# Filling the gap between the two channel halves (partitions 48–63) in the output projection, its weights and its residual tiles

A Trainium2 kernel in Tile, reviewed for correctness before it was run.

## The reference

~~~python
import numpy as np
import jax
import jax.numpy as jnp
def _softmax(x, axis=-1):
    return jax.nn.softmax(x, axis=axis)
def _gelu(x):
    return jax.nn.gelu(x, approximate=True)
def _silu(x):
    return jax.nn.silu(x)
def _sigmoid(x):
    return jax.nn.sigmoid(x)
def _layernorm(x, axis=-1, eps=1e-5):
    m = jnp.mean(x, axis=axis, keepdims=True)
    v = jnp.var(x, axis=axis, keepdims=True)
    return (x - m) / jnp.sqrt(v + eps)
def _scatter_add(tgt, idx, src, axis=0):
    return tgt.at[idx].add(src)
def _segment_sum(src, seg, n):
    return jax.ops.segment_sum(src, seg, n)
kernel_name = 'mk_conv_preact_d2_conv_nchw48_42d280'
def setup_inputs(seed: int = 0):
    np.random.seed(seed)
    _w = jnp.asarray
    def _rec_inputs():
        import jax
        import jax.numpy as jnp
        _gk = jax.random.key(seed)
        x = -0.0005963 + 1.001 * jax.random.normal(jax.random.fold_in(_gk, 1), (1, 48, 256, 256), jnp.float32)
        return x
    x = _rec_inputs()
    def _L0_conv_setup():
        import jax, jax.numpy as jnp
        import numpy as np
        KSIZE, STRIDE, PAD = (4, 4, 4)
        NUM_HEADS = 8
        DIM = 48
        EPS = 1e-12
        def _patch_idx(h, w):
            oh = (h + 2 * PAD - KSIZE) // STRIDE + 1
            ow = (w + 2 * PAD - KSIZE) // STRIDE + 1
            ri = jnp.arange(oh)[:, None] * STRIDE + jnp.arange(KSIZE)[None, :]
            ci = jnp.arange(ow)[:, None] * STRIDE + jnp.arange(KSIZE)[None, :]
            return (oh, ow, ri, ci)
        def unfold(x):
            b, c, h, w = x.shape
            xp = jnp.pad(x, ((0, 0), (0, 0), (PAD, PAD), (PAD, PAD)))
            oh, ow, ri, ci = _patch_idx(h, w)
            p = xp[:, :, ri[:, None, :, None], ci[None, :, None, :]]
            p = p.transpose(0, 1, 4, 5, 2, 3)
            return p.reshape(b, c * KSIZE * KSIZE, oh * ow)
        def fold(cols, h, w):
            b, ckk, n = cols.shape
            c = ckk // (KSIZE * KSIZE)
            oh, ow, ri, ci = _patch_idx(h, w)
            p = cols.reshape(b, c, KSIZE, KSIZE, oh, ow).transpose(0, 1, 4, 5, 2, 3)
            y = jnp.zeros((b, c, h + 2 * PAD, w + 2 * PAD), cols.dtype)
            y = y.at[:, :, ri[:, None, :, None], ci[None, :, None, :]].add(p)
            return y[:, :, PAD:PAD + h, PAD:PAD + w]
        def dwconv3x3(x, w):
            return jax.lax.conv_general_dilated(x, w, window_strides=(1, 1), padding=[(1, 1), (1, 1)], dimension_numbers=('NCHW', 'OIHW', 'NCHW'), feature_group_count=x.shape[1])
        def _l2norm(x):
            nrm = jnp.sqrt(jnp.sum(x * x, axis=-2, keepdims=True))
            return x / jnp.maximum(nrm, EPS)
        key = jax.random.key(seed)
        ks = jax.random.split(key, 4)
        x = jax.random.normal(ks[0], (1, DIM, 256, 256), jnp.float32)
        w_qkv = jax.random.normal(ks[1], (3 * DIM, DIM), jnp.float32) * 0.05
        w_dw = jax.random.normal(ks[2], (3 * DIM, 1, 3, 3), jnp.float32) * 0.05
        temperature = jnp.ones((NUM_HEADS, 1, 1), jnp.float32)
        w_proj = jax.random.normal(ks[3], (DIM, DIM), jnp.float32) * 0.05
        return {'x': x, 'w_qkv': w_qkv, 'w_dw': w_dw, 'temperature': temperature, 'w_proj': w_proj}
    _L0_conv_all = _L0_conv_setup()
    _L0_conv_in = {k: v for k, v in _L0_conv_all.items() if k in ('w_qkv', 'w_dw', 'temperature', 'w_proj', )}
    del _L0_conv_all
    def _L1_conv_setup():
        import jax, jax.numpy as jnp
        import numpy as np
        key = jax.random.key(seed)
        k1, k2, k3, k4 = jax.random.split(key, 4)
        B, C, H, W = (4, 48, 512, 512)
        T, ws = (3, 64)
        Ws = jax.random.normal(k2, (T, ws, ws), jnp.float32) / np.sqrt(ws)
        Hs = jax.random.normal(k3, (T, ws, ws), jnp.float32) / np.sqrt(ws)
        Cs = jax.random.normal(k4, (T, C, C), jnp.float32) / np.sqrt(C)
        x = jax.random.normal(k1, (B, C, H, W), jnp.float32)
        return {'x': x, 'Ws': Ws, 'Hs': Hs, 'Cs': Cs, 'window_size': ws}
    _L1_conv_all = _L1_conv_setup()
    _L1_conv_in = {k: v for k, v in _L1_conv_all.items() if k in ('Ws', 'Hs', 'Cs', )}
    del _L1_conv_all
    return {
        "x": x,
        "L0_conv_w_qkv": _L0_conv_in["w_qkv"],
        "L0_conv_w_dw": _L0_conv_in["w_dw"],
        "L0_conv_temperature": _L0_conv_in["temperature"],
        "L0_conv_w_proj": _L0_conv_in["w_proj"],
        "L1_conv_Ws": _L1_conv_in["Ws"],
        "L1_conv_Hs": _L1_conv_in["Hs"],
        "L1_conv_Cs": _L1_conv_in["Cs"],
    }
def reference(x, L0_conv_w_qkv, L0_conv_w_dw, L0_conv_temperature, L0_conv_w_proj, L1_conv_Ws, L1_conv_Hs, L1_conv_Cs):
    import jax
    import jax.numpy as jnp
    def _L0_conv_ref(x, w_qkv, w_dw, temperature, w_proj):
        import jax, jax.numpy as jnp
        import numpy as np
        KSIZE, STRIDE, PAD = (4, 4, 4)
        NUM_HEADS = 8
        DIM = 48
        EPS = 1e-12
        def _patch_idx(h, w):
            oh = (h + 2 * PAD - KSIZE) // STRIDE + 1
            ow = (w + 2 * PAD - KSIZE) // STRIDE + 1
            ri = jnp.arange(oh)[:, None] * STRIDE + jnp.arange(KSIZE)[None, :]
            ci = jnp.arange(ow)[:, None] * STRIDE + jnp.arange(KSIZE)[None, :]
            return (oh, ow, ri, ci)
        def unfold(x):
            b, c, h, w = x.shape
            xp = jnp.pad(x, ((0, 0), (0, 0), (PAD, PAD), (PAD, PAD)))
            oh, ow, ri, ci = _patch_idx(h, w)
            p = xp[:, :, ri[:, None, :, None], ci[None, :, None, :]]
            p = p.transpose(0, 1, 4, 5, 2, 3)
            return p.reshape(b, c * KSIZE * KSIZE, oh * ow)
        def fold(cols, h, w):
            b, ckk, n = cols.shape
            c = ckk // (KSIZE * KSIZE)
            oh, ow, ri, ci = _patch_idx(h, w)
            p = cols.reshape(b, c, KSIZE, KSIZE, oh, ow).transpose(0, 1, 4, 5, 2, 3)
            y = jnp.zeros((b, c, h + 2 * PAD, w + 2 * PAD), cols.dtype)
            y = y.at[:, :, ri[:, None, :, None], ci[None, :, None, :]].add(p)
            return y[:, :, PAD:PAD + h, PAD:PAD + w]
        def dwconv3x3(x, w):
            return jax.lax.conv_general_dilated(x, w, window_strides=(1, 1), padding=[(1, 1), (1, 1)], dimension_numbers=('NCHW', 'OIHW', 'NCHW'), feature_group_count=x.shape[1])
        def _l2norm(x):
            nrm = jnp.sqrt(jnp.sum(x * x, axis=-2, keepdims=True))
            return x / jnp.maximum(nrm, EPS)
        b, c, h, w = x.shape
        qkv = jnp.einsum('bchw,oc->bohw', x, w_qkv)
        qkv = dwconv3x3(qkv, w_dw)
        q, k, v = jnp.split(qkv, 3, axis=1)
        def heads(t):
            u = unfold(t)
            return u.reshape(b, NUM_HEADS, u.shape[1] // NUM_HEADS, u.shape[2])
        q, k, v = (heads(q), heads(k), heads(v))
        q = _l2norm(q)
        k = _l2norm(k)
        attn = jnp.einsum('bhcn,bhcm->bhnm', q, k) * temperature
        attn = jax.nn.softmax(attn, axis=-1)
        out = jnp.einsum('bhcn,bhnm->bhcm', v, attn)
        out = out.reshape(b, -1, out.shape[-1])
        out = fold(out, h, w)
        out = jnp.einsum('bchw,oc->bohw', out, w_proj)
        return out
    def _L1_conv_ref(x, Ws, Hs, Cs, window_size):
        import jax, jax.numpy as jnp
        import numpy as np
        B, C, H, W = x.shape
        ws = window_size
        xb = x.reshape(B, C, H // ws, ws, W // ws, ws)
        out = jnp.einsum('bcphqw,twW,thH,tcC->bCpHqW', xb, Ws, Hs, Cs)
        return out.reshape(B, C, H, W)
    def _gn(v, G=16, eps=1e-5):
        B_, C_, H_, W_ = v.shape
        g = v.reshape(B_, G, C_ // G, H_, W_)
        m = jnp.mean(g, axis=(2, 3, 4), keepdims=True)
        s = jnp.var(g, axis=(2, 3, 4), keepdims=True)
        return ((g - m) / jnp.sqrt(s + eps)).reshape(v.shape)
    def _ln_c(v, eps=1e-6):
        m = jnp.mean(v, axis=1, keepdims=True)
        s = jnp.var(v, axis=1, keepdims=True)
        return (v - m) / jnp.sqrt(s + eps)
    def _ln_t(v, eps=1e-5):
        m = jnp.mean(v, axis=-1, keepdims=True)
        s = jnp.var(v, axis=-1, keepdims=True)
        return (v - m) / jnp.sqrt(s + eps)
    def _to_tokens(v):
        B_, C_, H_, W_ = v.shape
        return v.reshape(B_, C_, H_ * W_).transpose(0, 2, 1)
    def _from_tokens(t, like):
        B_, C_, H_, W_ = like.shape
        return t.transpose(0, 2, 1).reshape(B_, C_, H_, W_)
    x = x + _L0_conv_ref(_gn(x), L0_conv_w_qkv, L0_conv_w_dw, L0_conv_temperature, L0_conv_w_proj)
    x = x + _L1_conv_ref(_gn(x), L1_conv_Ws, L1_conv_Hs, L1_conv_Cs, 64)
    return x
~~~

## The kernel before

This version read memory that it had not written, or went out of bounds:

~~~text
RuntimeError: Attempt to read data for psum tensor pps_50544 (id: 3043) accessed memory that's potentially conflicting with
  - pt_50492 (line 517, id: 3041)
  - pt_50501 (line 517, id: 3042)
~~~

~~~python
from contextlib import ExitStack
import concourse.bass as bass
import concourse.tile as tile
from concourse import mybir
from concourse._compat import with_exitstack
from concourse.masks import make_identity
F32 = mybir.dt.float32
F32R = mybir.dt.float32r
AF = mybir.ActivationFunctionType
ALU = mybir.AluOpType
AX = mybir.AxisListType
PSUM = bass.MemoryType.PSUM
DRAM = bass.MemoryType.DRAM
C = 48
H = W = 256
HALF = H // 2
P2 = 2 * C
KS = 4
KK = KS * KS
NH = 8
HD = C * KK // NH
NT = (H // KS) * (W // KS)
NBORDER = (H // KS + 2) * (W // KS + 2) - NT
EPS = 1e-5
TMAX = 60.0
CH = 7
CR = 9
HC = 3 * C // NH
NP1 = CH * HC
PX = W // KS
H0 = 2
M0 = H0 * HC
M1 = (NH - H0) * HC
GROUPS = [(0, H0), (H0, NH)]
NOT = 3
TP = 256
T3 = 3
WS = 64
@with_exitstack
def conv_preact_kernel(
    ctx: ExitStack,
    tc: tile.TileContext,
    x: bass.AP,
    w_qkvT: bass.AP,
    w_dw: bass.AP,
    temp: bass.AP,
    w_projT: bass.AP,
    Ws: bass.AP,
    Hs: bass.AP,
    Cs: bass.AP,
    gmat: bass.AP,
    hmat: bass.AP,
    chead: bass.AP,
    out: bass.AP,
):
    nc = tc.nc
    xc = x.rearrange("b c y x -> (b c) y x")
    oc = out.rearrange("b c y x -> (b c) y x")
    const = ctx.enter_context(tc.tile_pool(name="const", bufs=1))
    dram = ctx.enter_context(tc.tile_pool(name="dram", bufs=1, space=DRAM))
    TR = 2 * CR * KS + (CH - 1) * CR * KS
    CN = CR * PX
    t1 = [dram.tile([(h1 - h0) * HC, TR, W + 2], F32, name=f"t1_{h0}") for h0, h1 in GROUPS]
    qkv = [dram.tile([3, CH, HC * KK, CN + PX], F32, name=f"qkv{h}") for h in range(NH)]
    os_ = dram.tile([NT // TP, C * KK, TP], F32, name="os_")
    x1s = dram.tile([C, H, W], F32, name="x1s")
    ident = const.tile([128, 128], F32, name="ident")
    make_identity(nc, ident)
    ones = const.tile([C, 128], F32, name="ones")
    nc.vector.memset(ones, 1.0)
    gm = const.tile([P2, P2], F32, name="gm")
    nc.scalar.dma_start(out=gm, in_=gmat)
    wq = const.tile([P2, 2 * M0], F32, name="wq")
    nc.vector.memset(wq, 0.0)
    wr = const.tile([64 + C, M1], F32, name="wr")
    wp = const.tile([64 + C, C], F32, name="wp")
    for s in range(2):
        r = slice(s * C, (s + 1) * C)
        for h in range(NH if s == 0 else H0):
            o = s * M0 + h * HC if h < H0 else (h - H0) * HC
            nc.scalar.dma_start(
                out=(wq[r] if h < H0 else wr[0:C])[:, o : o + HC].rearrange("c (z e) -> c z e", z=3),
                in_=w_qkvT.rearrange("c (z h e) -> h c z e", z=3, h=NH)[h],
            )
        nc.scalar.dma_start(out=wp[s * 64 : s * 64 + C], in_=w_projT)
    dwt = const.tile([NP1, NH, 9], F32, name="dwt")
    dws = w_dw.rearrange("(z h e) i a b -> z e h (i a b)", z=3, h=NH)
    for z in range(3):
        for j in range(CH):
            p = j * HC + z * 6
            nc.sync.dma_start(out=dwt[p : p + 6], in_=dws[z])
    tb = const.tile([1, NH], F32, name="tb")
    nc.scalar.dma_start(out=tb, in_=temp.rearrange("h a b -> (a b) h"))
    tabs = const.tile([1, 2], F32, name="tabs")
    nc.vector.tensor_reduce(tabs[:, 0:1], tb, AX.X, ALU.max)
    nc.vector.tensor_reduce(tabs[:, 1:2], tb, AX.X, ALU.min, negate=True)
    tlarge = const.tile([1, 1], F32, name="tlarge")
    nc.vector.tensor_reduce(tlarge, tabs, AX.X, ALU.max)
    large = const.tile([1, 1], mybir.dt.int32, name="large")
    nc.vector.tensor_single_scalar(large, tlarge, TMAX, ALU.is_gt)
    nmx = const.tile([128, NH * NT // 128], F32, name="nmx")
    nc.vector.memset(nmx, 0.0)
    mean0 = const.tile([P2, 1], F32, name="mean0")
    rstd0 = const.tile([P2, 1], F32, name="rstd0")
    mean1 = const.tile([64 + C, 1], F32, name="mean1")
    rstd1 = const.tile([64 + C, 1], F32, name="rstd1")
    bias = const.tile([128, 2], F32, name="bias")
    same = const.tile([NP1, NP1], F32, name="same")
    nmul = const.tile([NP1, NH], F32, name="nmul")
    nadd = const.tile([NP1, 1], F32, name="nadd")
    def group_stats(st, g, mean, rstd, pool, pspool, parts):
        n = g.shape[0]
        mv = pool.tile([n, 2], F32, name="mv")
        nc.vector.bn_aggr(mv, st.rearrange("p n s -> p (n s)"))
        def over_group(v):
            ps = pspool.tile([n, 1], F32, name="pm", tag="pstat")
            for i, r in enumerate(parts):
                nc.tensor.matmul(ps, lhsT=g[r], rhs=v[r], start=(i == 0), stop=(i == len(parts) - 1))
            return ps
        pm = over_group(mv[:, 0:1])
        nc.vector.tensor_copy(mean, pm)
        d = pool.tile([n, 1], F32, name="gsd")
        nc.vector.tensor_sub(d, mv[:, 0:1], mean)
        e = pool.tile([n, 1], F32, name="gse")
        nc.vector.scalar_tensor_tensor(e, d, d, mv[:, 1:2], ALU.mult, ALU.add)
        pv = over_group(e)
        f = pool.tile([n, 1], F32, name="gsf")
        nc.vector.tensor_scalar_add(f, pv, EPS)
        nc.scalar.activation(f, f, AF.Sqrt)
        nc.vector.reciprocal(rstd, f)
    def pointwise(ps, dst, xs, on_vector=False):
        nc.tensor.matmul(ps[: 2 * M0], lhsT=wq, rhs=xs.rearrange("p a b -> p (a b)"), start=True, stop=True)
        src = ps[: 2 * M0].rearrange("p (a b) -> p a b", a=2)
        dst = dst[:, :, 1 : W + 1]
        if on_vector:
            nc.vector.tensor_scalar_add(dst, src, bias[: 2 * M0, 0:1])
        else:
            nc.scalar.activation(dst, src, AF.Identity, bias=bias[: 2 * M0, 0:1])
    def both_halves(t, y, n, base=0):
        return [t[:, base + s * HALF + y : base + s * HALF + y + n, :] for s in range(2)]
    class Strip:
        def __init__(self, j):
            self.j = j
        def load(self):
            self.xs = cv.tile([64 + C, 2, W], F32, name="xs", bufs=3)
            for s, rows in enumerate(both_halves(xc, 2 * self.j, 2)):
                nc.sync.dma_start(out=self.xs[s * 64 : s * 64 + C], in_=rows)
        def run(self, ps):
            self.ot = ots[self.j % len(ots)]
            for s in range(2):
                r = slice(s * 64, s * 64 + C)
                nc.tensor.matmul(
                    ps[:M1, s, :], lhsT=wr[r], rhs=self.xs[r].rearrange("p a b -> p (a b)"), start=True, stop=True
                )
            nc.scalar.activation(
                self.ot[:, :, 1 : W + 1],
                ps[:M1].rearrange("p s (a b) -> p (s a) b", a=2),
                AF.Identity,
                bias=bias[:M1, 1:2],
            )
        def store(self):
            for s, rows in enumerate(both_halves(t1[1], 2 * self.j, 2, base=1)):
                nc.sync.dma_start(out=rows, in_=self.ot[:, 2 * s : 2 * s + 2, :])
    class Depthwise:
        def __init__(self, h, r, pool=None):
            self.h, self.r = h, r
            self.pool, self.bufs = (pool, 4) if pool else (cv, 1)
        def load(self, engs=None):
            g = [i for i, (h0, h1) in enumerate(GROUPS) if h0 <= self.h < h1][0]
            c0 = (self.h - GROUPS[g][0]) * HC
            self.pad = self.pool.tile([NP1, KS + 2, W + 2], F32, name="pad", bufs=2 * self.bufs)
            rows = t1[g][c0 : c0 + HC, self.r * KS : self.r * KS + CH * CR * KS, :]
            rows = rows.rearrange("c (j y) x -> j c y x", j=CH)[:, :, : KS + 2, :]
            if engs:
                for j in range(CH):
                    engs[j % len(engs)].dma_start(out=self.pad[j * HC : (j + 1) * HC], in_=rows[j])
            else:
                nc.sync.dma_start(out=self.pad, in_=rows)
        def first(self):
            self.acc = self.pool.tile([NP1, KS, W], F32, name="acc", bufs=2)
            nc.scalar.mul(self.acc, self.pad[:, 0:KS, 0:W], dwt[:, self.h, 0:1])
        def taps_on_tensor(self, diag, ps):
            for i in range(2):
                for tap in range(9):
                    dy, dx = divmod(tap, 3)
                    y = dy + 2 * i
                    nc.tensor.matmul(
                        ps[:, i, :],
                        lhsT=diag[:, tap, :],
                        rhs=self.pad[:, y : y + 2, dx : dx + W],
                        start=(tap == 0),
                        stop=(tap == 8),
                    )
            self.acc = ps.rearrange("p i (a x) -> p (i a) x", a=2)
        def tap(self, tap):
            dy, dx = divmod(tap, 3)
            nc.vector.scalar_tensor_tensor(
                self.acc,
                self.pad[:, dy : dy + KS, dx : dx + W],
                dwt[:, self.h, tap : tap + 1],
                self.acc,
                ALU.mult,
                ALU.add,
            )
        def square(self):
            self.sq = self.pool.tile([NP1, KS, W], F32, name="sq", tag="t4" if self.bufs == 1 else "sq", bufs=self.bufs)
            nc.scalar.activation(self.sq, self.acc, AF.Square)
        def reduce(self):
            self.ss = self.pool.tile([NP1, PX], F32, name="ss", bufs=self.bufs)
            nc.vector.tensor_reduce(self.ss, self.sq.rearrange("p a (x b) -> p x a b", b=KS), AX.XY, ALU.add)
        def norm(self):
            self.pn = one.tile([NP1, PX], F32, name="pn", tag="one")
            nc.tensor.matmul(self.pn, lhsT=same, rhs=self.ss, start=True, stop=True)
        def root(self, on_scalar=False):
            n = self.pool.tile([NP1, PX], F32, name="n", bufs=2)
            nc.vector.tensor_scalar_max(n, self.pn, 1e-24)
            y = self.pool.tile([NP1, PX], F32, name="y", bufs=2)
            if on_scalar:
                nc.scalar.activation(n, n, AF.Sqrt)
                nc.vector.reciprocal(y, n)
                nc.vector.tensor_scalar(y, y, nmul[:, self.h : self.h + 1], nadd, ALU.mult, ALU.add)
                self.y = y
                return
            nc.vector.tensor_scalar(
                y.bitcast(mybir.dt.int32), n.bitcast(mybir.dt.int32), -0.5, 1597463007.0, ALU.mult, ALU.add
            )
            z = self.pool.tile([NP1, PX], F32, name="z", bufs=self.bufs)
            for _ in range(3):
                nc.vector.tensor_mul(z, y, y)
                nc.vector.scalar_tensor_tensor(z, z, -0.5, n, ALU.mult, ALU.mult)
                nc.vector.scalar_tensor_tensor(y, z, 1.5, y, ALU.add, ALU.mult)
            nc.vector.tensor_scalar(y, y, nmul[:, self.h : self.h + 1], nadd, ALU.mult, ALU.add)
            self.y = y
        def scale(self):
            self.o = self.pool.tile([NP1, KK, PX], F32, name="o", bufs=self.bufs)
            nc.vector.tensor_tensor(
                self.o.rearrange("p (a b) x -> p a b x", a=KS),
                self.acc.rearrange("p a (x b) -> p a b x", b=KS),
                self.y.rearrange("p (u v x) -> p u v x", u=1, v=1).to_broadcast([NP1, KS, KS, PX]),
                ALU.mult,
            )
        def high(self):
            self.oh = self.pool.tile([NP1, KK, PX], F32R, name="oh", bufs=self.bufs)
            nc.scalar.copy(self.oh, self.o)
        def low(self, eng=nc.vector):
            self.ol = self.pool.tile([NP1, KK, PX], F32R, name="ol", tag="t4", bufs=self.bufs)
            eng.tensor_sub(self.ol, self.o, self.oh.bitcast(F32))
        def store(self, parts=(0, 1, 2), eng=nc.gpsimd):
            px = slice(self.r * PX, (self.r + 1) * PX)
            for i in parts:
                eng.dma_start(
                    out=qkv[self.h][i].rearrange("j (c k) n -> (j c) k n", k=KK)[:, :, px],
                    in_=self.o if i == 2 else (self.ol if i else self.oh).bitcast(F32),
                )
    NB = NT // 128
    G = 2
    NM = NT // 512
    def load(to, src, n0, n1, eng=nc.sync):
        n = n0
        while n < n1:
            j = min(n // CN, CH - 1)
            m = min(n1, (j + 1) * CN if j < CH - 1 else NT)
            eng.dma_start(out=to[:, n - n0 : m - n0], in_=src[j, :, n - j * CN : m - j * CN])
            n = m
    def load_keys(kt, h, m, eng=nc.sync):
        col = m * 512, (m + 1) * 512
        k0, k1 = (qkv[h][i, :, HD : 2 * HD] for i in range(2))
        to = kt.bitcast(F32)
        load(to[0:HD, 0, :], k0, *col, eng)
        load(to[HD:128, 0, :], k1[:, 0:32], *col, eng)
        load(to[0:64, 1, :], k1[:, 32:], *col, eng)
        load(to[64:128, 1, :], k1[:, 32:], *col, eng)
    def load_queries(qt, h, g):
        col = g * 256, (g + 1) * 256
        to = qt.bitcast(F32)
        for i in range(2):
            qi = qkv[h][i, :, 0:HD]
            load(to[0:HD, i, :], qi, *col)
            load(to[HD:128, i, :], qi[:, 0:32], *col)
            load(to[i * 64 : (i + 1) * 64, 2, :], qi[:, 32:], *col)
    def logits(ps, qt, kts, q0, j):
        for i in range(2):
            for r in range(3):
                nc.tensor.matmul(
                    ps[:, i, :],
                    lhsT=qt[:, r, q0 : q0 + 128],
                    rhs=kts[2 * j + i][:, r // 2, :],
                    start=(r == 0),
                    stop=(r == 2),
                )
    def depthwise_all(h):
        rows = [Depthwise(h, r) for r in range(CR + 1)]
        rows[0].load()
        for i, d in enumerate(rows):
            if i < CR:
                rows[i + 1].load()
            d.first()
            for t in range(1, 9):
                d.tap(t)
            for f in (d.square, d.reduce, d.norm, d.root, d.scale, d.high, d.low, d.store):
                f()
    def depthwise_first():
        with tc.tile_pool(name="dg", bufs=1) as dg, tc.tile_pool(name="dps", bufs=3, space=PSUM) as dps:
            diag = dg.tile([NP1, 9, NP1], F32, name="diag")
            for t in range(9):
                nc.gpsimd.tensor_scalar_mul(diag[:, t, :], ident[:NP1, :NP1], dwt[:, 0, t : t + 1])
            rows = [Depthwise(0, r, dg) for r in range(CR + 1)]
            on_tensor = [r for r in range(CR + 1) if r % 2 == 0 or r == CR]
            def taps(r):
                if r in on_tensor:
                    rows[r].taps_on_tensor(diag, dps.tile([NP1, 2, 512], F32, name="dps"))
                else:
                    rows[r].first()
                    for t in range(1, 9):
                        rows[r].tap(t)
            for d in rows[:2]:
                d.load((nc.sync, nc.scalar))
            for d in rows[2:6]:
                d.load()
            with tc.manual_schedule(engines={mybir.EngineType.PE}):
                taps(0)
                for i in range(0, CR + 1, 2):
                    if i + 1 not in on_tensor:
                        taps(i + 1)
                    taps(min(i + 2, CR))
                    for d in rows[i + 6 : i + 8]:
                        d.load()
                    for d in rows[i : i + 2]:
                        late = d.r >= CR - 1
                        d.square()
                        d.reduce()
                        d.norm()
                        d.root(on_scalar=True)
                        d.scale()
                        d.high()
                        d.store((0,), nc.sync)
                        d.low(nc.vector if late else nc.gpsimd)
                        d.store((1,), nc.sync if late else nc.gpsimd)
                        d.store((2,), nc.gpsimd if late else nc.sync)
    with tc.tile_pool(name="xn", bufs=1) as xnp, tc.tile_pool(name="cst", bufs=1) as cst, tc.tile_pool(
        name="nps", bufs=2, space=PSUM
    ) as nps, tc.tile_pool(name="pw", bufs=4, space=PSUM) as pw:
        zr = cst.tile([128, W + 2], F32, name="zr")
        nc.gpsimd.memset(zr, 0.0)
        for (h0, h1), t in zip(GROUPS, t1):
            for y in (0, H + 1):
                nc.gpsimd.dma_start(out=t[:, y, :], in_=zr[: (h1 - h0) * HC])
        xr = xnp.tile([P2, HALF, W], F32, name="xr")
        parts = [16] * 7 + [8, 4, 4]
        st0 = cst.tile([P2, HALF * W // 512, 6], F32, name="st0")
        for i, LR in enumerate(parts):
            j = sum(parts[:i])
            for s in range(2):
                eng = nc.sync if s == 0 else nc.scalar
                eng.dma_start(
                    out=xr[s * C : (s + 1) * C, j : j + LR, :], in_=xc[:, s * HALF + j : s * HALF + j + LR, :]
                )
            for i in range(0, LR, 2):
                nc.vector.bn_stats(st0[:, (j + i) // 2, :], xr[:, j + i : j + i + 2, :].rearrange("p a b -> p (a b)"))
        group_stats(st0, gm, mean0, rstd0, cst, nps, [slice(0, P2)])
        nc.vector.tensor_scalar_mul(wq, wq, rstd0)
        nc.vector.tensor_scalar_mul(wr[0:C], wr[0:C], rstd0[0:C])
        nc.gpsimd.dma_start(out=wr[64 : 64 + C], in_=wr[0:C])
        for g, (w, k) in enumerate(((wq, P2), (wr, C))):
            m = w.shape[1]
            pb = nps.tile([128, 1], F32, name="pb0", tag="pstat")
            nc.tensor.matmul(pb[:m], lhsT=w[:k], rhs=mean0[:k], start=True, stop=True)
            nc.vector.tensor_scalar_mul(bias[:m, g : g + 1], pb[:m], -1.0)
        pick = cst.tile([2 * CH, NP1], F32, name="pick")
        nc.vector.memset(pick, 0.0)
        nc.vector.tensor_copy(
            pick.rearrange("k (j z c) -> k j z c", j=CH, z=3)[:, :, 0:2],
            ident[: 2 * CH, : 2 * CH]
            .rearrange("k (j z u) -> k j z u", j=CH, u=1)
            .to_broadcast([2 * CH, CH, 2, 6]),
        )
        pk = nps.tile([NP1, NP1], F32, name="pk", bufs=1)
        nc.tensor.matmul(pk, lhsT=pick, rhs=pick, start=True, stop=True)
        nc.vector.tensor_copy(same, pk)
        row = cst.tile([1, NH + 1, NP1], F32, name="row")
        rv = row.rearrange("u i (j z c) -> u i j z c", j=CH, z=3)
        nc.vector.memset(row, 0.0)
        for i in range(NH):
            nc.vector.tensor_copy(
                rv[:, i, :, 0, :], tb[:, i : i + 1].rearrange("u (j c) -> u j c", j=1).to_broadcast([1, CH, 6])
            )
        nc.vector.memset(rv[:, :NH, :, 1, :], 1.0)
        nc.vector.memset(rv[:, NH, :, 2, :], 1.0)
        pr = nps.tile([NP1, NH + 1], F32, name="pr", bufs=1)
        for i in range(NH + 1):
            nc.tensor.matmul(pr[:, i : i + 1], lhsT=row[:, i, :], rhs=ones[0:1, 0:1], start=True, stop=True)
        nc.vector.tensor_copy(nmul, pr[:, :NH])
        nc.vector.tensor_copy(nadd, pr[:, NH : NH + 1])
        OR = 8
        for y in range(0, HALF, OR):
            ot = xnp.tile([2 * M0, OR, W + 2], F32, name="ot0", bufs=4)
            nc.gpsimd.memset(ot[:, :, 0:1], 0.0)
            nc.gpsimd.memset(ot[:, :, W + 1 : W + 2], 0.0)
            for i in range(0, OR, 2):
                ps = pw.tile([128, 512], F32, name="pw")
                pointwise(ps, ot[:, i : i + 2, :], xr[:, y + i : y + i + 2, :], on_vector=(i // 2 % 2 == 1))
            for s, rows in enumerate(both_halves(t1[0], y, OR, base=1)):
                nc.sync.dma_start(out=rows, in_=ot[s * M0 : (s + 1) * M0])
    attention = ExitStack()
    convolution = ExitStack()
    cv = convolution.enter_context(tc.tile_pool(name="cv", bufs=1, side="right"))
    one = attention.enter_context(tc.tile_pool(name="one", bufs=2, space=PSUM))
    ots = [cv.tile([M1, 4, W + 2], F32, name=f"ot{i}") for i in range(NOT)]
    for t in ots:
        nc.gpsimd.memset(t[:, :, 0:1], 0.0)
        nc.gpsimd.memset(t[:, :, W + 1 : W + 2], 0.0)
    depthwise_first()
    with tc.If(nc.values_load(large) > 0):
        with tc.tile_pool(name="sps", bufs=2, space=PSUM) as sps:
            for j in range(HALF // 2):
                w = Strip(j)
                w.load()
                w.run(sps.tile([128, 2, 512], F32, name="sps"))
                w.store()
        for h in range(1, NH):
            depthwise_all(h)
        with tc.tile_pool(name="mk", bufs=NM) as mk, tc.tile_pool(name="mq", bufs=2) as mq, tc.tile_pool(
            name="mps", bufs=2, space=PSUM
        ) as mps:
            for h in range(NH):
                kts = []
                for m in range(NM):
                    kt = mk.tile([128, 2, 512], F32R, name="mkt")
                    load_keys(kt, h, m)
                    kts.append(kt)
                for nb in range(NB):
                    if nb % 2 == 0:
                        qt = mq.tile([128, 3, 256], F32R, name="mqt")
                        load_queries(qt, h, nb // 2)
                    mx = mq.tile([128, 4], F32, name="mx")
                    for j in range(4):
                        ps = mps.tile([128, 2, 512], F32, name="mps")
                        logits(ps, qt, kts, nb % 2 * 128, j)
                        cut = mq.tile([128, 1024], F32, name="cut")
                        nc.vector.tensor_scalar(
                            cut, ps.rearrange("p a b -> p (a b)"), 1.0, 0.0, ALU.mult, ALU.max, accum_out=mx[:, j : j + 1]
                        )
                    b = h * NB + nb
                    nc.vector.tensor_reduce(nmx[:, b : b + 1], mx, AX.X, ALU.max, negate=True)
    with tc.tile_pool(name="ahead", bufs=2) as ah, tc.tile_pool(name="ae", bufs=3) as ae, tc.tile_pool(
        name="asm", bufs=6
    ) as asm, tc.tile_pool(name="ao", bufs=1) as ao, tc.tile_pool(name="big", bufs=3, space=PSUM) as big:
        MB = 8
        NK = NB // MB
        NG = NB // G
        keys, queries, values, oaccs = {}, {}, {}, {}
        def load_key(h, m, eng=nc.sync):
            keys[h, m] = ah.tile([128, 2, 512], F32R, name="kt", bufs=14)
            load_keys(keys[h, m], h, m, eng)
        def load_query(h, g):
            queries[h, g] = ah.tile([128, 3, 256], F32R, name="qt", bufs=2)
            load_queries(queries[h, g], h, g)
        def load_value(h, m):
            vt = ah.tile([HD, 4 * 128], F32, name="vt")
            load(vt, qkv[h][2, :, 2 * HD :], m * 512, (m + 1) * 512)
            values[h, m] = vt
        def turn(h, m):
            ps = one.tile([128, 4, HD], F32, name="pst", tag="one")
            for i in range(4):
                nc.tensor.transpose(ps[:, i, :], values[h, m][:, i * 128 : (i + 1) * 128], ident[:HD, :HD])
            vT = ah.tile([128, 4, HD], F32, name="vT", bufs=9)
            nc.scalar.copy(vT, ps)
            values[h, m] = vT
        e0 = ao.tile([128, NH * NB], F32, name="e0")
        nc.scalar.activation(e0, nmx, AF.Exp)
        def scores(h, nb):
            b = h * NB + nb
            e = ae.tile([128, NT], F32, name="e")
            zs = asm.tile([128, 4], F32, name="zs")
            kts = [keys[h, m] for m in range(NM)]
            for j in range(4):
                ps = big.tile([128, 2, 512], F32, name="big")
                logits(ps, queries[h, nb // 2], kts, nb % 2 * 128, j)
                nc.scalar.activation(
                    e[:, j * 1024 : (j + 1) * 1024],
                    ps.rearrange("p a b -> p (a b)"),
                    AF.Exp,
                    bias=nmx[:, b : b + 1],
                    accum_out=zs[:, j : j + 1],
                )
            return h, nb, e, zs
        def normalised(h, nb, e, zs):
            b = h * NB + nb
            zt = asm.tile([128, 1], F32, name="zt")
            nc.vector.tensor_reduce(zt, zs, AX.X, ALU.add)
            zu = asm.tile([128, 1], F32, name="zu")
            nc.vector.scalar_tensor_tensor(zu, e0[:, b : b + 1], float(NBORDER), zt, ALU.mult, ALU.add)
            rz = asm.tile([128, 1], F32, name="rz")
            nc.vector.reciprocal(rz, zu)
            vn = asm.tile([128, HD], F32, name="vn")
            nc.vector.tensor_scalar_mul(vn, values[h, nb // 4][:, nb % 4, :], rz)
            return e, vn
        def weigh(h, g, blocks, k):
            ps = big.tile([128, 2, 512], F32, name="big")
            for j in range(MB):
                mb = k * MB + j
                for i, (e, vn) in enumerate(blocks):
                    for p in (0, 64):
                        nc.tensor.matmul(
                            ps[p : p + 64, j // 4, j % 4 * HD : (j % 4 + 1) * HD],
                            lhsT=e[:, mb * 128 + p : mb * 128 + p + 64],
                            rhs=vn,
                            start=(i == 0),
                            stop=(i == G - 1),
                        )
            if g == 0:
                oaccs[h, k] = ao.tile([128, 2, 4 * HD], F32, name="oacc", bufs=5)
                nc.vector.tensor_copy(oaccs[h, k], ps[:, :, : 4 * HD])
            else:
                nc.vector.tensor_add(oaccs[h, k], ps[:, :, : 4 * HD], oaccs[h, k])
        def store(h, m):
            pt = one.tile([HD, 4, 128], F32, name="pt", tag="one")
            for i in range(4):
                nc.tensor.transpose(pt[:, i, :], oaccs[h, m // 2][:, m % 2, i * HD : (i + 1) * HD], ident)
            oo = asm.tile([HD, 512], F32, name="oo", bufs=2)
            nc.scalar.copy(oo, pt.rearrange("p i n -> p (i n)"))
            for i in range(512 // TP):
                nc.gpsimd.dma_start(
                    out=os_[m * (512 // TP) + i, h * HD : (h + 1) * HD, :], in_=oo[:, i * TP : (i + 1) * TP]
                )
        RP = TP // PX * KS
        xts, pots = {}, {}
        def image_rows(w, s, sub):
            y = w * WS + s * 2 * RP + sub * RP
            return slice(y, y + RP)
        def load_input(xt, w, sub):
            for s in range(2):
                nc.sync.dma_start(
                    out=xt[s * 64 : s * 64 + C, sub * RP : (sub + 1) * RP], in_=xc[:, image_rows(w, s, sub), :]
                )
        def load_output(ot, t):
            for s in range(2):
                nc.sync.dma_start(
                    out=ot[s * 64 : s * 64 + C],
                    in_=os_[t // 2 * 4 + s * 2 + t % 2].rearrange("(c k) n -> c k n", k=KK),
                )
        load_query(0, 0)
        for m in range(NM):
            load_key(0, m, (nc.scalar, nc.sync, nc.gpsimd)[m % 3])
        for m in range(2):
            load_value(0, m)
            turn(0, m)
        strips = [[Strip(s)] if s < HALF // 2 else [] for s in range(NH * NG * NK + 2)]
        for s in range(2):
            for w in strips[s]:
                w.load()
        with tc.manual_schedule():
            load_query(0, 1)
            block = scores(0, 0)
            for h in range(NH):
                more = h + 1 < NH
                rows = {r: Depthwise(h + 1, r) for r in range(CR + 1)} if more else {}
                for g in range(NG):
                    p, d, n = rows.get(g - 2), rows.get(g - 1), rows.get(g)
                    if not more and g == 0:
                        convolution.close()
                        xw = ctx.enter_context(tc.tile_pool(name="xw", bufs=1, side="right"))
                        early = ExitStack()
                        pa = early.enter_context(tc.tile_pool(name="pa", bufs=1, side="right"))
                        xts[0] = xw.tile([64 + C, 2 * RP, W], F32, name="xwt")
                        for sub in range(2):
                            load_input(xts[0], 0, sub)
                    if h == 0 and 0 < g <= 6:
                        load_value(0, g + 1)
                    if more and CR + 2 <= g < CR + 6:
                        for m in range(2):
                            load_value(h + 1, (g - CR - 2) * 2 + m)
                    if more and CR + 3 <= g < CR + 6:
                        for m in range(2):
                            load_key(h + 1, (g - CR - 3) * 2 + m)
                    blocks = [normalised(*block)]
                    block = scores(h, g * G + 1)
                    if more and g == NG - 1:
                        load_key(h + 1, 6)
                        load_key(h + 1, 7, nc.gpsimd)
                    if g + 2 < NG:
                        load_query(h, g + 2)
                    elif more:
                        load_query(h + 1, g + 2 - NG)
                    if p:
                        p.store((2,))
                    if d:
                        for t in range(1, 4):
                            d.tap(t)
                    second = block
                    if g + 1 < NG:
                        block = scores(h, (g + 1) * G)
                    elif more:
                        block = scores(h + 1, 0)
                    blocks.append(normalised(*second))
                    if d:
                        for t in range(4, 9):
                            d.tap(t)
                    if g == 0 and rows:
                        rows[0].load()
                    if p:
                        p.high()
                    if d:
                        d.square()
                    if n:
                        n.first()
                    for k in range(NK):
                        s = (h * NG + g) * NK + k
                        weigh(h, g, blocks, k)
                        if k == 0 and d:
                            d.reduce()
                        if k == 0 and p:
                            p.low(nc.gpsimd)
                            p.store((0, 1))
                        for w in strips[s]:
                            w.run(big.tile([128, 2, 512], F32, name="big"))
                        for w in strips[s + 2]:
                            w.load()
                        for w in strips[s - 1] if s else []:
                            w.store()
                        if k == 2 and d:
                            d.norm()
                            d.root()
                        if k == 2 and g + 1 in rows:
                            rows[g + 1].load()
                        if k == 3 and d:
                            d.scale()
                        if h == 0 and 0 < g <= 6 and k == 0:
                            turn(0, g + 1)
                        if more and CR + 2 <= g < CR + 6 and k in (0, 2):
                            turn(h + 1, (g - CR - 2) * 2 + k // 2)
                        if g == 0 and h > 0 and k == 0:
                            for m in range(6, 8):
                                store(h - 1, m)
                        if g == NG - 1 and k > 0:
                            for m in range(2 * k - 2, 2 * k):
                                store(h, m)
                        if not more and g == NG - 1 and k == 1:
                            pots[0] = pa.tile([64 + C, KK, TP], F32, name="pa")
                            load_output(pots[0], 0)
            for m in range(6, 8):
                store(NH - 1, m)
    attention.close()
    l1c = ctx.enter_context(tc.tile_pool(name="l1c", bufs=1))
    xk = ctx.enter_context(tc.tile_pool(name="xk", bufs=2))
    gm2 = l1c.tile([64 + C, 64 + C], F32, name="gm2")
    nc.vector.memset(gm2, 0.0)
    for i in (0, 64):
        for j in (0, 64):
            nc.scalar.dma_start(out=gm2[i : i + C, j : j + C], in_=gmat[0:C, 0:C])
    with tc.tile_pool(name="pj", bufs=3) as pj, tc.tile_pool(name="pjs", bufs=1) as pjs, tc.tile_pool(
        name="pps", bufs=3, space=PSUM
    ) as pps, tc.tile_pool(name="pp1", bufs=1, space=PSUM) as pp1:
        st1 = pjs.tile([64 + C, HALF * W // 512, 6], F32, name="st1")
        def store_x1(w, sub, eng):
            for s in range(2):
                eng.dma_start(
                    out=x1s[:, image_rows(w, s, sub), :], in_=xts[w][s * 64 : s * 64 + C, sub * RP : (sub + 1) * RP]
                )
        NTP = HALF // RP
        with tc.manual_schedule(engines={mybir.EngineType.SP}):
            for t in range(NTP):
                w, sub = divmod(t, 2)
                if t:
                    pots[t] = pj.tile([64 + C, KK, TP], F32, name="pot")
                    load_output(pots[t], t)
                if w:
                    if sub == 0:
                        xts[w] = (pjs if w == 1 else xk).tile([64 + C, 2 * RP, W], F32, name="xk")
                    load_input(xts[w], w, sub)
                xt = xts[w][:, sub * RP : (sub + 1) * RP]
                xv = xt.rearrange("p (py ki) (px kj) -> p ki kj py px", ki=KS, kj=KS)
                for ki in range(KS):
                    ps = pps.tile([128, KS, TP], F32, name="pps")
                    for i in range(0, KS, 2):
                        for s in range(2):
                            nc.tensor.matmul(
                                ps[s * 64 : s * 64 + C, i : i + 2, :],
                                lhsT=wp[s * 64 : s * 64 + C],
                                rhs=pots[t][s * 64 : s * 64 + C, ki * KS + i : ki * KS + i + 2, :],
                                start=True,
                                stop=True,
                            )
                    nc.vector.tensor_add(
                        xv[:, ki],
                        ps[: 64 + C].rearrange("p k (py px) -> p k py px", py=RP // KS),
                        xv[:, ki],
                    )
                for i in range(0, RP, 2):
                    nc.vector.bn_stats(
                        st1[:, (t * RP + i) // 2, :], xt[:, i : i + 2, :].rearrange("p a b -> p (a b)")
                    )
                if w == 1:
                    store_x1(w, sub, nc.gpsimd)
            for w in (0, 2, 3):
                for sub in range(2):
                    store_x1(w, sub, nc.sync)
        halves = [slice(s * 64, s * 64 + C) for s in range(2)]
        group_stats(st1, gm2, mean1, rstd1, pjs, pp1, halves)
        csn = l1c.tile([64 + C, T3 * C], F32, name="csn")
        for s in range(2):
            nc.scalar.dma_start(
                out=csn[s * 64 : s * 64 + C].rearrange("c (t d) -> c t d", t=T3), in_=Cs.rearrange("t c d -> c t d")
            )
            r = slice(s * 64, s * 64 + C)
            nc.vector.tensor_scalar_mul(csn[r], csn[r], rstd1[r])
        mrow = pjs.tile([C, 128], F32, name="mrow")
        nc.vector.tensor_scalar_mul(mrow, ones, mean1[0:C])
        pb1 = pp1.tile([128, T3 * C], F32, name="pb1")
        nc.tensor.matmul(pb1, lhsT=mrow, rhs=csn[0:C], start=True, stop=True)
        cbias = l1c.tile([128, T3 * C], F32, name="cbias")
        nc.vector.tensor_copy(cbias, pb1)
    early.close()
    with tc.tile_pool(name="lz", bufs=2) as lz, tc.tile_pool(name="lr", bufs=3) as lr, tc.tile_pool(name="ly", bufs=3) as ly, tc.tile_pool(name="ps1", bufs=2, space=PSUM) as ps1, tc.tile_pool(
        name="ps2", bufs=2, space=PSUM
    ) as ps2, tc.tile_pool(name="ps3", bufs=1, space=PSUM) as ps3:
        wsb = lz.tile([128, T3, 128], F32, name="wsb", bufs=1)
        nc.vector.memset(wsb, 0.0)
        hsb = lz.tile([128, T3, WS], F32, name="hsb", bufs=1)
        for s in range(2):
            r = slice(s * WS, (s + 1) * WS)
            nc.scalar.dma_start(out=wsb[r, :, r], in_=Ws.rearrange("t w v -> w t v"))
            nc.scalar.dma_start(out=hsb[r], in_=Hs.rearrange("t h g -> h t g"))
        HW = WS // 2
        units = [(yw, xh) for yw in (0, 2, 3, 1) for xh in range(2)]
        NQ = 3
        rts, zts, parts = {}, {}, {}
        def load_rows(u, q):
            yw, xh = units[u]
            rt = rts[u, q] = lr.tile([128, 8, 128], F32, name="lrt")
            for s in range(2):
                c0 = s * 24 + q * 8
                nc.sync.dma_start(
                    out=rt[s * WS : (s + 1) * WS],
                    in_=x1s[c0 : c0 + 8, yw * WS : (yw + 1) * WS, xh * 128 : (xh + 1) * 128].rearrange("c y x -> y c x"),
                )
        def over_c(u):
            yw, xh = units[u]
            xcol = slice(xh * 128, (xh + 1) * 128)
            xq = xts[yw]
            zt = zts[u] = lz.tile([128, T3 * C, WS], F32, name="lzt")
            zv = zt.rearrange("p k (s y) -> p s y k", s=2)
            for y0 in range(0, HW, 3):
                n = min(3, HW - y0)
                pa = ps1.tile([128, 2, 512], F32, name="pa")
                for i in range(n):
                    for s in range(2):
                        r = slice(s * 64, s * 64 + C)
                        nc.tensor.matmul(
                            pa[:, s, i * T3 * C : (i + 1) * T3 * C],
                            lhsT=xq[r, y0 + i, xcol],
                            rhs=csn[r],
                            start=True,
                            stop=True,
                        )
                nc.vector.tensor_tensor(
                    zv[:, :, y0 : y0 + n, :],
                    pa[:, :, : n * T3 * C].rearrange("p s (y k) -> p s y k", y=n),
                    cbias.rearrange("p (u v k) -> p u v k", u=1, v=1).to_broadcast([128, 2, n, T3 * C]),
                    ALU.subtract,
                )
                yield
        def over_w(u, c0, c1):
            yt = ly.tile([128, T3, 512], F32, name="lyt")
            for t in range(T3):
                pb = ps2.tile([128, 4, 128], F32, name="pb2")
                for i in range(4):
                    for s, c in enumerate((c0, c1)):
                        nc.tensor.matmul(
                            pb[s * WS : (s + 1) * WS, i, :],
                            lhsT=zts[u][:, t * C + c + i, :],
                            rhs=wsb[:, t, :],
                            start=True,
                            stop=True,
                        )
                nc.scalar.copy(yt[:, t, :], pb.rearrange("p i x -> p (i x)"))
            return yt
        def over_h(u, q):
            pc = ps3.tile([128, 2, 512], F32, name="pc")
            for t in range(T3):
                for b in range(2):
                    for s in range(2):
                        r = slice(s * WS, (s + 1) * WS)
                        nc.tensor.matmul(
                            pc[b * WS : (b + 1) * WS, s, :],
                            lhsT=hsb[r, t, :],
                            rhs=parts[u, q][b][r, t, :],
                            start=(t == 0),
                            stop=(t == T3 - 1),
                        )
            residual(u, q, pc)
        def residual(u, q, pc):
            yw, xh = units[u]
            rv = rts[u, q].rearrange("p i x -> p (i x)")
            nc.vector.tensor_add(rv, pc.rearrange("p b n -> p (b n)"), rv)
            for s in range(2):
                c0 = s * 24 + q * 8
                nc.gpsimd.dma_start(
                    out=oc[c0 : c0 + 8, yw * WS : (yw + 1) * WS, xh * 128 : (xh + 1) * 128].rearrange("c y x -> y c x"),
                    in_=rts[u, q][s * WS : (s + 1) * WS],
                )
        with tc.manual_schedule():
            for _ in over_c(0):
                pass
            late = None
            for u in range(len(units)):
                if u == 1:
                    xts[1] = xw.tile([64 + C, HW, W], F32, name="xwt")
                    for s in range(2):
                        nc.sync.dma_start(
                            out=xts[1][s * 64 : s * 64 + C], in_=x1s[:, WS + s * HW : WS + (s + 1) * HW, :]
                        )
                ahead = over_c(u + 1) if u + 1 < len(units) else iter(())
                for q in range(NQ):
                    load_rows(u, q)
                    parts[u, q] = []
                    for b in range(2):
                        c0 = b * 24 + q * 8
                        parts[u, q].append(over_w(u, c0, c0 + 4))
                        for _ in range(2):
                            next(ahead, None)
                        if b == 0 and late:
                            over_h(*late)
                    late = u, q
            over_h(*late)
def kernel(**inputs):
    import numpy as _np
    import concourse.bacc as _bacc
    from concourse.bass_utils import run_bass_kernel_spmd as _run
    chan = _np.arange(P2) % C
    half = _np.arange(P2) // C
    gmat = (chan[:, None] // 3 == chan[None, :] // 3).astype(_np.float32) / _np.float32(6)
    hmat = (
        (half[:, None] == half[None, :]) & (chan[:, None] // 6 == chan[None, :] // 6)
    ).astype(_np.float32)
    chead = (chan[:, None] // 6 == _np.arange(NH)[None, :]).astype(_np.float32)
    given = [
        ("x", _np.asarray(inputs["x"])),
        ("w_qkvT", _np.asarray(inputs["L0_conv_w_qkv"]).T),
        ("w_dw", _np.asarray(inputs["L0_conv_w_dw"])),
        ("temp", _np.asarray(inputs["L0_conv_temperature"])),
        ("w_projT", _np.asarray(inputs["L0_conv_w_proj"]).T),
        ("Ws", _np.asarray(inputs["L1_conv_Ws"])),
        ("Hs", _np.asarray(inputs["L1_conv_Hs"])),
        ("Cs", _np.asarray(inputs["L1_conv_Cs"])),
        ("gmat", gmat),
        ("hmat", hmat),
        ("chead", chead),
    ]
    nc = _bacc.Bacc("TRN2", target_bir_lowering=False, num_devices=1)
    arrays, args = {}, []
    for name, a in given:
        a = _np.ascontiguousarray(a)
        arrays[f"in_{name}_dram"] = a
        args.append(nc.dram_tensor(f"in_{name}_dram", a.shape, mybir.dt.from_np(a.dtype), kind="ExternalInput").ap())
    args.append(nc.dram_tensor("out_0_dram", (1, C, H, W), F32, kind="ExternalOutput").ap())
    with tile.TileContext(nc) as tc:
        conv_preact_kernel(tc, *args)
    r = _run(nc, [arrays], core_ids=[0])
    return r.results[0]["out_0_dram"]
~~~

## The change

The projection keeps the two image halves at partitions 0–47 and 64–111, and the vector engine adds and takes statistics over all 112 partitions at once. The change gives the partitions between the halves defined contents. The projection weight is zero-padded to 64 columns, so the first half's matmul also writes zeros to PSUM partitions 48–63. Partitions 32–63 of each residual tile are cleared before the input rows are loaded over 32–47.

~~~diff
--- before.py
+++ after.py
@@ -72,18 +72,19 @@
     nc.scalar.dma_start(out=gm, in_=gmat)
     wq = const.tile([P2, 2 * M0], F32, name="wq")
     nc.vector.memset(wq, 0.0)
     wr = const.tile([64 + C, M1], F32, name="wr")
-    wp = const.tile([64 + C, C], F32, name="wp")
+    wp = const.tile([64 + C, 64], F32, name="wp")
+    nc.vector.memset(wp, 0.0)
     for s in range(2):
         r = slice(s * C, (s + 1) * C)
         for h in range(NH if s == 0 else H0):
             o = s * M0 + h * HC if h < H0 else (h - H0) * HC
             nc.scalar.dma_start(
                 out=(wq[r] if h < H0 else wr[0:C])[:, o : o + HC].rearrange("c (z e) -> c z e", z=3),
                 in_=w_qkvT.rearrange("c (z h e) -> h c z e", z=3, h=NH)[h],
             )
-        nc.scalar.dma_start(out=wp[s * 64 : s * 64 + C], in_=w_projT)
+        nc.scalar.dma_start(out=wp[s * 64 : s * 64 + C, 0:C], in_=w_projT)
     dwt = const.tile([NP1, NH, 9], F32, name="dwt")
     dws = w_dw.rearrange("(z h e) i a b -> z e h (i a b)", z=3, h=NH)
     for z in range(3):
         for j in range(CH):
@@ -562,8 +563,9 @@
                         xw = ctx.enter_context(tc.tile_pool(name="xw", bufs=1, side="right"))
                         early = ExitStack()
                         pa = early.enter_context(tc.tile_pool(name="pa", bufs=1, side="right"))
                         xts[0] = xw.tile([64 + C, 2 * RP, W], F32, name="xwt")
+                        nc.vector.memset(xts[0][32:64], 0.0)
                         for sub in range(2):
                             load_input(xts[0], 0, sub)
                     if h == 0 and 0 < g <= 6:
                         load_value(0, g + 1)
@@ -666,18 +668,20 @@
                     load_output(pots[t], t)
                 if w:
                     if sub == 0:
                         xts[w] = (pjs if w == 1 else xk).tile([64 + C, 2 * RP, W], F32, name="xk")
+                        nc.gpsimd.memset(xts[w][32:64], 0.0)
                     load_input(xts[w], w, sub)
                 xt = xts[w][:, sub * RP : (sub + 1) * RP]
                 xv = xt.rearrange("p (py ki) (px kj) -> p ki kj py px", ki=KS, kj=KS)
                 for ki in range(KS):
                     ps = pps.tile([128, KS, TP], F32, name="pps")
                     for i in range(0, KS, 2):
                         for s in range(2):
+                            m = 64 if s == 0 else C
                             nc.tensor.matmul(
-                                ps[s * 64 : s * 64 + C, i : i + 2, :],
-                                lhsT=wp[s * 64 : s * 64 + C],
+                                ps[s * 64 : s * 64 + m, i : i + 2, :],
+                                lhsT=wp[s * 64 : s * 64 + C, 0:m],
                                 rhs=pots[t][s * 64 : s * 64 + C, ki * KS + i : ki * KS + i + 2, :],
                                 start=True,
                                 stop=True,
                             )
~~~

## The check

The check is the build for the chip, then a run in the instruction-level simulator with its race detector on. The run must end, and the outputs must be finite and agree with the reference within bounds. The ways it can end:

A. it passes
B. a data race: two accesses to the same memory (SBUF, PSUM or DRAM) that nothing orders, a PSUM bank conflict among them
C. a semaphore race: a wait that different increments can meet, or an increment or clear that is not ordered with a wait and can change what the wait sees
D. deadlock or hang: instructions wait on each other for ever, whether the build finds the cycle, the simulator stops, or the run times out
E. NaN or inf turns up in an output or on the way
F. wrong values: finite, but they differ from the reference by more than the check allows
G. a read of memory that was never written or still holds another tile's data, or an access out of bounds
H. the build refuses the kernel: no space, an operand or instruction that the hardware rules do not allow, or a check of the builder such as low-precision accumulation
I. the chip stops the program with an error

## The review, before the run

**The reported read.** `nc.vector.tensor_add(xv[:, ki], ps[: 64 + C]…)` reads 112 PSUM partitions. Before the change the matmuls wrote 0–47 and 64–111, so 48–63 still belonged to the `pt` tiles.
- Now `m = 64 if s == 0 else C` writes 0–63 and 64–111. With `i` in (0, 2) each half fills both banks of the `[128, 4, 256]` tile, so no byte of the read is left over.
- `lhsT=wp[0:48, 0:64]` is fully written. `nc.vector.memset(wp, 0.0)` covers it, and the DMA then fills `0:C`. The overlap orders the two.

**has_written.** The PSUM page of the Trainium skill says a starting matmul clears bits per bank and per 32-partition quadrant written. M=64 at partition 0 touches quadrants 0–1, and M=48 at 64 touches 2–3. Neither clears the other, and nothing accumulates here.

**The other operand, `xv`.**
- `xts[0]` gets `nc.vector.memset(xts[0][32:64], 0.0)`; `xts[1..3]` get the gpsimd memset at `sub == 0`. Both cover all 32 rows, so both values of `sub` are covered.
- Load DMAs write 0–47 and 64–111. The 32–47 overlap follows the memset in code order, so real data wins.
- Starting at partition 32 with 32 partitions is a legal quadrant access, and GpSimd touches only SBUF.

**Slots and deadlock.**
- The vector memset is now the first write of `xts[0]`, in program order under `manual_schedule()`. It waits for the `cv` tiles to be released.
- Strips end near step 65, in early h=1. Depthwise for head 7 ends at h=6, g=11. The memset is at h=7, g=0, so every awaited access is earlier in program order.
- In the projection loop the gpsimd memsets need slots nobody later frees: one in `pjs`, two in `xk` with `bufs=2`. `store_x1(1, …)` on gpsimd waits for the vector adds, whose loads are earlier in SP order. No cycle appears.

**Space.**
- `wp` grows by 64 bytes per partition.
- The attention phase is tightest. Constants are about 4.5 KB, the left pools about 154 KB and `cv` about 53 KB. The total is about 211,600 bytes against about 212,800 usable, so 64 more fit.
- The last phase comes to about 211,200 bytes.
- PSUM is 3×2 banks for `pps` plus two in `pp1`, which makes 8.

**After the point where the old run stopped.**
- `bn_stats` fills `st1[:, 0..63]` on 112 partitions. Gap rows have mean 0 and variance 0.
- `gm2` is zeroed first, so mean1 is 0 in the gap and rstd1 is about 316. Both are finite, and neither is used.
- `csn` rows 48–63 are unwritten, but every access is through `csn[r]` or `csn[0:C]`. `pots` and the reloaded `xts[1]` are likewise read by halves only.
- `over_c` has 11 steps (32 rows by 3), and each unit calls `next(ahead)` 12 times. `over_c(1)` therefore finishes before u=1 reloads `xwt` over `xts[0]`.
- Columns read from the `over_c` PSUM tile are `n * 144`, at most 432, and all are written. `pb2` and `pc` are written whole.
- `ly` with 3 buffers suffices: `over_h(*late)` frees two before the next `b == 1` tile.

**Indices and numerics.**
- `image_rows` gives w·64 + s·32 + sub·16. `load_output` block `t // 2 * 4 + s * 2 + t % 2` matches it.
- At h=7, g=15, k=1, `store` has just written blocks 0–3, before `load_output(pots[0], 0)` needs 0 and 2.
- The padded columns add exact zeros, so real channels are unchanged.
- `rts` channels b·24+q·8+s·4+i agree with the layout of `pc`.

**Least trusted place.** `group_stats(st1, gm2, …, halves)` accumulates two K=48 matmuls from row tiles 0 and 64 into the same bank and quadrants. The PSUM page of the Trainium skill reports that overlapping writes of that kind can collide on silicon. Both are in-order matmuls of one engine with one accumulation group, so the simulator should order them. The old run stopped before reaching this point, so nothing has exercised it.

Chances: A 76%, B 5%, C 1%, D 3%, E 2%, F 5%, G 5%, H 2%, I 1%.

Forecast: A.

## The result

The version failed with a data race.

~~~text
PsumBankConflict: PSUM bank conflict (core 0): PE WRITE(pm_50860) and the earlier PE WRITE(pm_50860) both use PSUM bank 6, partitions 0-31, and nothing orders them: the earlier instruction is PE instruction #23563 and engine PE is only synchronized with PE instructions through #23562. PSUM collision: two Tensor Engine matmuls from different row tiles (stationary operands at SBUF partitions 0 and 64, tiling mode 64x128) write the same PSUM bank quadrant (partitions 0-111 and 0-111) without ordering. The PE array runs different row tiles of one tiling mode concurrently; on trn2 this is NRT error 1004 (PSUM_COLLISION) at 4 or more fp32 columns per matmul and silently wrong sums at 1-2 columns. Order the two with a semaphore wait, or put them on different banks. (neuron-cc's scheduler fences such pairs, in a pass concourse does not run; Tile serializes the accesses to each PSUM bank.)
Prior Instruction I-50861 :  PE Matmult wait:S[DVE_49]>=6279 out=[dt.float32@pm_50860_set:[[1, 112], [1, 1]]] in=[dt.float32@mv_50858_set:[[2, 48], [1, 1]], dt.float32@gm2_50525_set:[[112, 48], [1, 112]]] start_tensor_calc=True stop_tensor_calc=False tile_size=(64, 128) tile_position=(0, 0)  update:S[PE_49]++1
Current Instruction I-50862 :  PE Matmult wait:S[DMAHW3_49]>=7552 out=[dt.float32@pm_50860_set:[[1, 112], [1, 1]]] in=[dt.float32@mv_50858_set+128:[[2, 48], [1, 1]], dt.float32@gm2_50525_set+7168:[[112, 48], [1, 112]]] start_tensor_calc=False stop_tensor_calc=True tile_size=(64, 128) tile_position=(64, 0)  update:S[PE_49]++1
~~~

## The repair

A later version passed the same check. Against the failing version:

~~~diff
--- before.py
+++ after.py
@@ -109,22 +109,19 @@
     same = const.tile([NP1, NP1], F32, name="same")
     nmul = const.tile([NP1, NH], F32, name="nmul")
     nadd = const.tile([NP1, 1], F32, name="nadd")
-    def group_stats(st, g, mean, rstd, pool, pspool, parts):
+    def group_stats(st, g, mean, rstd, pool, pspool):
         n = g.shape[0]
         mv = pool.tile([n, 2], F32, name="mv")
         nc.vector.bn_aggr(mv, st.rearrange("p n s -> p (n s)"))
-        def over_group(v):
-            ps = pspool.tile([n, 1], F32, name="pm", tag="pstat")
-            for i, r in enumerate(parts):
-                nc.tensor.matmul(ps, lhsT=g[r], rhs=v[r], start=(i == 0), stop=(i == len(parts) - 1))
-            return ps
-        pm = over_group(mv[:, 0:1])
+        pm = pspool.tile([n, 1], F32, name="pm", tag="pstat")
+        nc.tensor.matmul(pm, lhsT=g, rhs=mv[:, 0:1], start=True, stop=True)
         nc.vector.tensor_copy(mean, pm)
         d = pool.tile([n, 1], F32, name="gsd")
         nc.vector.tensor_sub(d, mv[:, 0:1], mean)
         e = pool.tile([n, 1], F32, name="gse")
         nc.vector.scalar_tensor_tensor(e, d, d, mv[:, 1:2], ALU.mult, ALU.add)
-        pv = over_group(e)
+        pv = pspool.tile([n, 1], F32, name="pv", tag="pstat")
+        nc.tensor.matmul(pv, lhsT=g, rhs=e, start=True, stop=True)
         f = pool.tile([n, 1], F32, name="gsf")
         nc.vector.tensor_scalar_add(f, pv, EPS)
         nc.scalar.activation(f, f, AF.Sqrt)
@@ -358,7 +355,7 @@
                 )
             for i in range(0, LR, 2):
                 nc.vector.bn_stats(st0[:, (j + i) // 2, :], xr[:, j + i : j + i + 2, :].rearrange("p a b -> p (a b)"))
-        group_stats(st0, gm, mean0, rstd0, cst, nps, [slice(0, P2)])
+        group_stats(st0, gm, mean0, rstd0, cst, nps)
         nc.vector.tensor_scalar_mul(wq, wq, rstd0)
         nc.vector.tensor_scalar_mul(wr[0:C], wr[0:C], rstd0[0:C])
         nc.gpsimd.dma_start(out=wr[64 : 64 + C], in_=wr[0:C])
@@ -699,8 +696,7 @@
             for w in (0, 2, 3):
                 for sub in range(2):
                     store_x1(w, sub, nc.sync)
-        halves = [slice(s * 64, s * 64 + C) for s in range(2)]
-        group_stats(st1, gm2, mean1, rstd1, pjs, pp1, halves)
+        group_stats(st1, gm2, mean1, rstd1, pjs, pp1)
         csn = l1c.tile([64 + C, T3 * C], F32, name="csn")
         for s in range(2):
             nc.scalar.dma_start(
~~~

## Which parts matter

Each of these was run through the same check:

- only the part of the repair at lines 127 to 127 (from `pv = over_group(e)`) of the failing version: failed with a data race, as before
- the repair without its part at lines 116 to 121 (from `def over_group(v):`) of the failing version: was refused by the build ("AssertionError: matmul contraction dimension (K) mismatch: lhsT has 96, rhs has 1 /   line 862, in kernel: conv_preact_kernel(tc, *args) /   line 362, in conv_preact_kernel: group_stats(st0, gm, mean0, rstd0, cst, nps)")

## Why

The fault is in lines that the change did not touch. `group_stats` sums over `parts` with `nc.tensor.matmul(ps, lhsT=g[r], rhs=v[r], start=(i == 0), stop=(i == len(parts) - 1))`. The second call passes `halves`, the slices 0–47 and 64–111.

**The arithmetic.**
- The two matmuls have K=48 and read stationary operands at SBUF partitions 0 and 64. The tool reports `tile_size=(64, 128)` with `tile_position=(0, 0)` and `tile_position=(64, 0)`, so they are two row tiles of one tiling mode.
- The offsets agree with the slices: `gm2_50525_set+7168` is 64 rows of 112, and `mv_50858_set+128` is 64 rows of 2.
- Both write the same `pm` tile, 112 partitions by one fp32 column, so bank and quadrants coincide. The output pattern `[[1, 112], [1, 1]]` is the same in both instructions.

**The order.** The first matmul waits on `S[DVE_49]>=6279`. The second waits only on `S[DMAHW3_49]>=7552`. Neither waits on the tensor engine, and the message says PE "is only synchronized with PE instructions through #23562", while the first matmul is #23563. The array may therefore run both row tiles at once into one bank and quadrant. Being one accumulation group does not order them.

The previous version held the same lines. Its run stopped earlier, at the read of a `pps` tile, so the conflict appeared only once that read was mended.

**Why the other split matmuls do not conflict.**
- `Strip.run`, `over_c` and `over_h` index a bank by `s`, so the row tiles write different banks.
- The projection writes partitions 0–63 and 64–111 of a bank, which are different quadrants.
- Within one PSUM tile, only `group_stats` put two row tiles on the same bank and the same quadrants.

**The repair.** It issues one matmul, `nc.tensor.matmul(pm, lhsT=g, rhs=mv[:, 0:1], start=True, stop=True)`, and the same for `pv`. K is then 112, and no second writer exists. This removes the concurrency itself, so it is a cure.

The sums stay the same. `nc.vector.memset(gm2, 0.0)` zeroes rows 48–63, and the DMAs fill only the four 48×48 blocks, so the gap contributes zero times a finite value. That value is finite because the change under review clears the gap in the residual tiles and writes zeros there from the projection.

**The runs of parts.**
- The `pv` part alone failed with a data race as before, so the `pm` pair alone is enough to fail the check.
- Leaving out lines 116–121 shows nothing about the race. With the parameter gone, `parts` inside `over_group` resolves to the enclosing `parts = [16] * 7 + [8, 4, 4]`. Then `g[16]` is a row of 96 and `v[16]` has one element, which matches the message "lhsT has 96, rhs has 1".
- The reverse case, `pm` replaced and the `pv` pair kept, was not run. That pair has the same shape and row tiles.

The new signature and the removal of `halves` only follow from this. The first call already used one slice, `slice(0, P2)`, hence one matmul. The change's `wp` padding, `m` and memsets do not cause the conflict: M=64 and M=48 at partition 0 touch the same two quadrants.

The message says that "Tile serializes the accesses to each PSUM bank", yet no PE wait stands on this pair. Nothing shown explains why.

## On a chip

Yes: the PSUM page of the Trainium skill records, measured on trn2, that two tensor-engine writes from different row tiles of one mode into one bank and quadrant collide, with silently wrong sums at 1–2 fp32 columns. Here each matmul writes one column, so the group mean and variance, and through `rstd1`, `csn` and `cbias` the output, could be wrong with no error reported. This kernel itself was not run on a chip.

## The review in hindsight

The review named the exact place and the exact rule: `group_stats(st1, gm2, …, halves)`, two K=48 row tiles on one bank and the same quadrants. It then gave B 5% and forecast A, so it held the cause and chose another letter.

The step that went wrong is "Both are in-order matmuls of one engine with one accumulation group, so the simulator should order them." It took issue order on one engine for ordering, and assumed without support that the checker would do the same. The rule it had just cited is precisely the exception to that order, leaving the synchronisation to software. It also confined the hazard to "silicon", although the check runs a race detector.

Counting would have shown the collision pattern before any run, though not whether Tile puts a wait between the two matmuls. The row tiles are 0 and 64, the output is 112 partitions in one bank, and no instruction of another engine lies between the two matmuls. A comparison with `Strip.run`, `over_c` and `over_h`, which give each `s` its own bank, would have shown that this site lacks the same separation.

The closing remark, "nothing has exercised it", was right and called for a larger share on B. The checks of the gap fill and the zeroed `gm2` were sound; the repair rests on them.

## What to carry to other kernels

Where a contraction is split into matmuls whose operands start at different partitions, such as 0 and 64, list the bank and the 32-partition quadrants that each one writes. If two row tiles of one tiling mode share a bank and quadrant, program order and a common accumulation group do not order them. Give them separate banks and add the two results, or a semaphore wait, or a single matmul whose added rows are zero in one operand and finite in the other. When a repair lets a run go further, read the code after the old stopping point as untested.
